# A change to a kernel

A Trainium2 kernel in raw Bass. Each change is traced through the code before it is run; then its result is given, and at the end why.

## The inputs

From the reference program:

~~~python
kernel_name = 'mk_vit_tower_cls_d1_tok_img512_r4_086c2f'
~~~

The reference program's inputs, by name, type and shape:

~~~text
x: float32 [64, 2, 104, 104]
cls_tok: float32 [1, 1, 128]
L0_tok_gamma: float32 [10, 104, 104]
L0_tok_beta: float32 [10, 104, 104]
L0_tok_W: float32 [128, 10, 8, 8]
L0_tok_b: float32 [128]
L0_attn_Wq: float32 [128, 128]
L0_attn_Wk: float32 [128, 128]
L0_attn_Wv: float32 [128, 128]
L0_attn_memory0: float32 [128, 128]
L0_ffn_W: float32 [7, 160, 160]
L0_ffn_b: float32 [7, 160]
~~~

## The kernel

This version passes the check below. Parts that the changes do not touch are left out, as marked.

~~~python
from contextlib import ExitStack
import concourse.bass as bass
from concourse import mybir
F32 = mybir.dt.float32
F32R = mybir.dt.float32r
ALU = mybir.AluOpType
ACT = mybir.ActivationFunctionType
AX = mybir.AxisListType
P = 128
B = 64
E = 128
S = 104
HALF = 4
N = S // (2 * HALF)
PATCHES = N * N
SHIFTS = 5
LR = 0.01
LN_EPS = 1e-5
TOK_EPS = 1e-7
PIXELS = 2 * SHIFTS * S * S
TILES = (PATCHES + 1) // 2
PER_GROUP = 4
GROUPS = (TILES + PER_GROUP - 1) // PER_GROUP
TOKENS = 2 * PER_GROUP
COLS = TOKENS * B
EARLY = 5
WARM = 14
EARLY_SHIFTS = 2
LEAD = 2
START = -LEAD * PER_GROUP
CONV_END = 71
ROW_SLOTS = 4
ROW = (N + N + 1) * B
RING = 2 * N
G_SLOTS = 10
VALUE_SLOTS = 8
STATE_SLOTS = 8
H_SLOTS = 5
H2_SLOTS = 4
OUT_SLOTS = 3
PRODUCTS = 3
TERM_ROWS = PRODUCTS * TOKENS * 2
STAT_CHUNKS = [(0, 16), (16, 16), (32, 20), (52, 16), (68, 16), (84, 8), (92, 12)]
STATS = [(0, 4, "mid", 3), (100, 4, "mid", 3), (0, 4, "edge", 2), (100, 4, "edge", 2),
         (4, 48, "edge", 3), (52, 48, "edge", 3)] + [(4 * q, 4, "mid", 5) for q in range(1, 25)]
WQ, WK, WV, MEM, IDENT, SAME, BIAS, OWN = range(8)
def tokens_of(g):
    return range(TOKENS * g, min(TOKENS * g + TOKENS, PATCHES))
def tiles_of(g):
    return range(PER_GROUP * g, min(PER_GROUP * g + PER_GROUP, TILES))
def pieces(g):
    cuts, out = [tokens_of(g)[0], tokens_of(g)[-1] + 1], []
    cuts[1:1] = [t for t in tokens_of(g)[1:] if t % RING == 0]
    for a, z in zip(cuts, cuts[1:]):
        mid = a + (z - a + 1) // 2 if z - a > 4 else z
        out += [(a, mid - a)] + ([(mid, z - mid)] if mid < z else [])
    return out
def conv_items(g):
    return [(g, s, a, n) for s in range(SHIFTS) for a, n in pieces(g)]
LATE_ITEMS = [item for g in range(EARLY - 1, GROUPS) for item in conv_items(g) if g >= EARLY or item[1] >= EARLY_SHIFTS]
LATE_COST = [n for _, _, _, n in LATE_ITEMS]
FIRST = (6, 3, 2, 1, 1, 1, 1, 1)
def late_item_step(i):
    if i < sum(FIRST):
        return START + next(k for k in range(len(FIRST)) if i < sum(FIRST[:k + 1]))
    return int(sum(LATE_COST[sum(FIRST):i]) / sum(LATE_COST[sum(FIRST):]) * CONV_END)
ITEM_STEPS = [late_item_step(i) for i in range(len(LATE_ITEMS))]
GROUP_STEP = {g: max(st for (gi, _, _, _), st in zip(LATE_ITEMS, ITEM_STEPS) if gi == g) for g in range(EARLY - 1, GROUPS)}
def last_group_of_row(r):
    return (N * r + N - 1) // TOKENS
TAIL = PER_GROUP * (GROUPS - 4)
BACK = 4
def sum_step(t):
    return t - t % PER_GROUP + 1 + t % PER_GROUP // 2
def add_step(g):
    return PER_GROUP * g + 2 * PER_GROUP - 1
def affine_step(g):
    return add_step(g) + 1 + PER_GROUP
def finish_step(t):
    return affine_step(t // PER_GROUP) + 1 + t % PER_GROUP
LAST = GROUPS - 2
LAST_TILES = range(PER_GROUP * LAST, TILES)
EARLY_ROWS = 4
BY_SCALAR = ((2, 4), (3, 4))
def pool_scales(r, s):
    return SHIFTS * (r - 1) + s + 1 - len([at for at in BY_SCALAR if at <= (r, s)])
FIRST_SCALES = (-7, -5, -4, -3, -2)
def scale_step(r, s):
    if r == EARLY_ROWS:
        return FIRST_SCALES[s]
    g = last_group_of_row(r - 2)
    steps = [st for (gi, si, _, _), st in zip(LATE_ITEMS, ITEM_STEPS) if gi == g and si == s]
    return 1 + max(steps)
LATE_SCALES = [(r, s, scale_step(r, s)) for r in range(EARLY_ROWS, N) for s in range(SHIFTS)]
def tower(nc, x_rows, x_windows, first_offsets, first_gamma, gamma, beta, weight, smalls, cls_tok, out, parked):
    with ExitStack() as ctx:
        def sb(name, shape, dtype=F32):
            return ctx.enter_context(nc.sbuf_tensor(name, shape, dtype))
        def pb(name):
            return ctx.enter_context(nc.psum_tensor(name, [P, 512], F32))
        def sem(name):
            return ctx.enter_context(nc.semaphore(name))
        images = sb("images", [P, S, S])
        rows = sb("rows", [P, ROW_SLOTS, 2 * N + 1, B])
        gam = sb("gam", [P, SHIFTS, PATCHES])
        gam_first = sb("gam_first", [P, SHIFTS, N])
        bet = sb("bet", [P, SHIFTS, PATCHES])
        wt = sb("wt", [P, SHIFTS, E])
        small = sb("small", [P, 8, E])
        scaled = sb("scaled", [P, SHIFTS, RING, B])
        g_t = sb("g_t", [P, G_SLOTS, COLS])
        g_high = sb("g_high", [P, 2, COLS], F32R)
# ... lines 113 to 117 left out
        terms = sb("terms", [P, GROUPS, E], F32R)
        term_parts = sb("term_parts", [P, 2, 2, 2, E], F32R)
# ... lines 120 to 122 left out
        zeros = sb("zeros", [P, E])
        ones = sb("ones", [P, E])
# ... lines 125 to 159 left out
        turn_ps = pb("turn")
# ... lines 161 to 164 left out
        second_ps = pb("second_ps")
# ... lines 166 to 178 left out
        first_offsets_in = sem("first_offsets_in")
        row_in = [sem(f"row_in{i}") for i in range(ROW_SLOTS)]
        images_in = [sem(f"images_in{i}") for i in range(len(STAT_CHUNKS))]
        terms_parked = sem("terms_parked")
        terms_in = sem("terms_in")
# ... lines 184 to 187 left out
        zeros_ready = sem("zeros_ready")
# ... lines 189 to 199 left out
        table_low_ready = sem("table_low_ready")
# ... lines 201 to 211 left out
        scaled_first = sem("scaled_first")
        scaled_rows = sem("scaled_rows")
        scaled_by_scalar = sem("scaled_by_scalar")
        conv_step = sem("conv_step")
        group_done = sem("group_done")
        g_ready = sem("g_ready")
        early_terms = sem("early_terms")
# ... lines 219 to 243 left out
        def tile_no(t):
            return t + 2
        def states_to(t):
            return 1 + 2 * (t + 1)
        def gain_of(t):
            return ln2_gain[:, ln2_col(t):ln2_col(t) + 1]
        def shift_of(t):
            return ln2_shift[:, ln2_col(t):ln2_col(t) + 1]
        def out_bank(g):
            return {LAST - 1: conv_ps[0], LAST: conv_ps[1], LAST + 1: vr_ps}.get(g, out_ps)
        def turn_bank(g):
            return turn_ps if g <= LAST else conv_ps[0]
        def vr_bank(t):
            return turn_ps if t >= TAIL + PER_GROUP and t % 2 else vr_ps
        def rho_of(t):
            return last_rstd[:, t - LAST_TILES[0]:t - LAST_TILES[0] + 1] if t in LAST_TILES else rstd[
                :, t // PER_GROUP, t % PER_GROUP:t % PER_GROUP + 1]
        def high_of(g):
            return last_high[:] if g > LAST else g_high[:, g % 2, 0:len(tiles_of(g)) * E]
        def low_of(g):
            return last_low[:] if g > LAST else g_low[:, g % 2, 0:len(tiles_of(g)) * E]
        def ln2_tiles(g):
            return LAST_TILES if g == LAST else tiles_of(g)
        def ln2_part(buf, g):
            return buf[:, g + BACK, PER_GROUP:PER_GROUP + len(ln2_tiles(g)) + (g == 0)]
        def banks_of(t):
            g = t // PER_GROUP
            if g == LAST - 1:
                return conv_ps[0], conv_ps[1]
            return (turn_ps, None) if g > LAST else (first_ps, second_ps)
        def ln2_col(t):
            return t if t < PER_GROUP else t + 1
        def ln2_cols(g):
            return ln2_col(ln2_tiles(g)[0]), ln2_col(ln2_tiles(g)[-1]) + (2 if g == 0 else 1)
        def wait_scaled(eng, s, a, n):
            last = (a + n - 1) // N
            if a // N == 0:
                eng.wait_ge(scaled_first, s + 1)
            if (last, s) in BY_SCALAR:
                eng.wait_ge(scaled_by_scalar, BY_SCALAR.index((last, s)) + 1)
            elif last > 0:
                eng.wait_ge(scaled_rows, pool_scales(last, s))
        def wait_group(eng, g):
            if g < EARLY:
                eng.wait_ge(g_whole, g + 1)
            else:
                eng.wait_ge(g_ready, g + 1)
        def tile_of(buf, slots, t):
            at = (t % PER_GROUP) * E
            return buf[t // PER_GROUP % slots][:, at:at + E]
        def scale_shift(eng, r, s):
            offsets = (r if s < 3 else r - 1) % ROW_SLOTS
            right = N + (s - 1) % 2
            window = rows[:, r % ROW_SLOTS, 0:N] if s == 0 else rows[:, offsets, right:right + N]
            gains = (gam_first[:, s] if r == 0 else gam[:, s, r * N:r * N + N]).unsqueeze(2).to_broadcast([P, N, B])
            at = r % 2 * N
            return eng.tensor_tensor(scaled[:, s, at:at + N], window, gains, ALU.mult)
        block = ctx.enter_context(nc.Block())
        @block.sync
        def _(sp):
            def load_row(r):
                if r >= ROW_SLOTS:
                    sp.wait_ge(scaled_rows, pool_scales(r - 3, SHIFTS - 1))
                    sp.wait_ge(scaled_by_scalar, len([at for at in BY_SCALAR if at[0] <= r - 3]))
                sp.dma_start(rows[:, r % ROW_SLOTS], x_windows[:, r]).then_inc(row_in[r % ROW_SLOTS], 16)
            def load_images(i):
                row, count = STAT_CHUNKS[i]
                sp.dma_start(images[:, row:row + count], x_rows[:, row:row + count]).then_inc(images_in[i], 16)
            def store(g):
                sp.wait_ge(result_ready, g + 1)
                count = len(tiles_of(g))
                block_of = result[g % OUT_SLOTS].rearrange("p (k e) -> p k e", e=E)
                for half in range(2):
                    sp.dma_start(out[:, bass.ds(1 + TOKENS * g + half, count, 2)],
                                 block_of[half * B:half * B + B, 0:count]).then_inc(stored[g % OUT_SLOTS], 16)
            sp.dma_start(gam_first[:], first_gamma).then_inc(first_gamma_in, 16)
            sp.dma_start(rows[:, 0, 0:N], x_windows[:, 0, 0:N]).then_inc(row_in[0], 16)
            sp.dma_start(wt[:], weight).then_inc(weight_in, 16)
            sp.dma_start(rows[:, 0, N:2 * N + 1], x_windows[:, 0, N:2 * N + 1]).then_inc(first_right_in, 16)
            sp.dma_start(rows[:, ROW_SLOTS - 1, N:2 * N + 1], first_offsets).then_inc(first_offsets_in, 16)
            sp.dma_start(gam[:], gamma).then_inc(gamma_in, 16)
            sp.dma_start(bet[:], beta).then_inc(beta_in, 16)
            sp.dma_start(small[:], smalls).then_inc(small_in, 16)
            load_row(1)
            load_images(0)
            load_images(1)
            load_images(2)
            load_row(2)
            load_images(3)
            load_images(4)
            sp.wait_ge(scaled_first, SHIFTS)
            load_row(3)
            load_images(5)
            load_images(6)
            sp.wait_ge(terms_zero, 1)
            sp.wait_ge(terms_parked, 32)
            full = PATCHES // TOKENS
            for prod, part in enumerate((0, 1, 0)):
                at, src = prod * 2 * TOKENS, parked[0:full * TOKENS, :, part].rearrange("(g j) k e -> (j k) g e", j=TOKENS)
                sp.dma_start(terms[at:at + 2 * TOKENS, 0:full].bitcast(F32), src).then_inc(terms_in, 16)
                sp.dma_start(terms[at:at + 2, full].bitcast(F32), parked[full * TOKENS, :, part]).then_inc(terms_in, 16)
            load_row(4)
            next_row = 5
            for t in range(START, TAIL):
                while next_row < N and (next_row - 3 < EARLY_ROWS or scale_step(next_row - 3, SHIFTS - 1) < t):
# ... lines 349 to 370 left out
        def _(pe):
            def conv(item):
# ... lines 373 to 379 left out
                if a + n == tokens_of(g)[-1] + 1:
                    last.then_inc(conv_step, 1)
                    if s == SHIFTS - 1 and g >= EARLY:
                        cols = len(tokens_of(g)) * B
                        pe.matmul(conv_ps[g % 2][:, 0:cols], terms[:, g], own_scales[:, 0:cols], start=False, stop=True,
                                  skip_group_check=True).then_inc(group_done, 1)
            def conv_shifts(g, a, z):
                for item in conv_items(g):
                    if a <= item[1] < z:
                        conv(item)
            def late_conv(t, half):
                share = [i for i, st in enumerate(ITEM_STEPS) if st == t]
                mid = (len(share) + 1) // 2
                for i in share[:mid] if half == 0 else share[mid:]:
                    conv(LATE_ITEMS[i])
            def early(g):
                if g > 0:
                    pe.wait_ge(g_whole, g)
                    pe.wait_ge(h_ready, g)
                pe.matmul(turn_ps[:, 0:COLS], terms[:, g], own_scales[:], start=True, stop=True).then_inc(early_terms, 1)
# ... lines 400 to 438 left out
            def step(t):
                g, i = t // PER_GROUP, t % PER_GROUP
                if t == START:
                    late_conv(t, 0)
                if i == 0 and g + LEAD < GROUPS:
                    turn(g + LEAD)
                if t > START:
                    late_conv(t, 0)
                if t + PER_GROUP >= 0:
                    vr(t + PER_GROUP)
                if i == 1 and g + LEAD + 1 < EARLY:
                    early(g + LEAD + 1)
                late_conv(t, 1)
                if i == 0 and g >= 0:
                    if g > 0:
                        pe.wait_ge(state_ready, states_to(t - 1))
                    products(g)
                    if g > 0:
                        pe.wait_ge(h2_ready, tile_no(t - PER_GROUP - 1))
                        reads(g - 1)
            def tail():
                g = TAIL // PER_GROUP
                turn(LAST)
                turn(LAST + 1)
                pe.wait_ge(state_ready, states_to(TAIL - 1))
                products(g)
                vr(TAIL + 4)
                pe.wait_ge(h_ready, LAST + 1)
                vr(TAIL + 5)
                pe.wait_ge(h2_ready, tile_no(TAIL - PER_GROUP - 1))
                reads(g - 1)
                vr(TAIL + 6)
                vr(TAIL + 7)
                pe.wait_ge(h_ready, GROUPS)
                products(g + 1)
                vr(TAIL + 8)
                vr(TAIL + 9)
                pe.wait_ge(h2_ready, tile_no(TAIL - 1))
                reads(g)
                vr(TAIL + 10)
                vr(TAIL + 11)
                vr(TAIL + 12)
                pe.wait_ge(state_ready, states_to(TAIL + 3))
                products(LAST)
                products(LAST + 1)
                pe.wait_ge(state_ready, states_to(TAIL + 7))
                reads(g + 1)
                reads(LAST)
                reads(LAST + 1)
# ... lines 488 to 493 left out
            pe.wait_ge(gamma_in, 16)
            pe.wait_ge(beta_in, 16)
            pe.wait_ge(ones_ready, 1)
            for blk, ps in enumerate((turn_ps, second_ps)):
                count = P if blk == 0 else PATCHES - P
                for kind, table in enumerate((bet, gam)):
                    for s in range(SHIFTS):
                        last = pe.matmul(ps[0:count, kind * E:kind * E + E], table[:, s, blk * P:blk * P + count],
                                         wt[:, s], start=(kind == 0 and s == 0), stop=(kind == 1 and s == SHIFTS - 1),
                                         skip_group_check=True)
                    if kind == 0:
                        pe.matmul(ps[0:count, 0:E], ones[:, 0:count], small[:, BIAS], start=False, stop=False,
                                  skip_group_check=True)
                last.then_inc(tables_done, 1)
            pe.wait_ge(centered, 3)
            pe.matmul(out_ps[:, 0:E], wk_c[:], wq_c[:], start=True, stop=True, skip_group_check=True)
# ... lines 510 to 513 left out
            pe.wait_ge(cls_t_ready, 1)
            pe.wait_ge(w_vr_ready, 2)
            pe.matmul(vr_ps[:, 0:2 * E], cls_t[:], w_vr[:], start=True, stop=True).then_inc(vr_done, 1)
            conv_shifts(2, 0, SHIFTS)
            pe.wait_ge(vr_ready, 1)
            pe.matmul(first_ps[:, 0:E], values[:, VALUE_SLOTS - 1, 0], values[:, VALUE_SLOTS - 1, 1], start=False,
                      stop=True, skip_group_check=True).then_inc(cls_state_done, 1)
            conv_shifts(3, 0, 4)
            pe.wait_ge(sums_ready, 2)
            pe.wait_ge(w_low_ready, 1)
            pe.matmul(out_ps[:, 2 * E:2 * E + 2], small[:, SAME], sums[:], start=True,
                      stop=True).then_inc(image_sums_done, 1)
            conv_shifts(3, 4, SHIFTS)
            conv_shifts(EARLY - 1, 0, EARLY_SHIFTS)
            pe.wait_ge(scale_cols_ready, 1)
            pe.matmul(out_ps[:, 0:B], scale_cols[:], small[:, IDENT, 0:B], start=True,
                      stop=True).then_inc(scale_rows_done, 1)
            pe.wait_ge(own_scales_ready, 1)
            pe.wait_ge(state_ready, 1)
            pe.matmul(out_ps[:, 0:E], cls_t[:], state[:, STATE_SLOTS - 1, 1], start=True,
                      stop=True).then_inc(out_done, 1)
            pe.wait_ge(terms_in, 16 * 2 * PRODUCTS)
            pe.wait_ge(table_low_ready, 2)
            early(0)
            for t in range(START, TAIL):
                step(t)
            tail()
        @block.scalar
        def _(act):
            def group_out(g):
                cols = len(tokens_of(g)) * B
                if g < EARLY:
                    act.wait_ge(conv_step, SHIFTS * (g + 1))
                else:
                    act.wait_ge(group_done, g - EARLY + 1)
                if g >= G_SLOTS:
                    act.wait_ge(out_done, tile_no(tiles_of(g - G_SLOTS)[-1]))
                act.copy(g_t[:, g % G_SLOTS, 0:cols], conv_ps[g % 2][:, 0:cols]).then_inc(g_ready, 1)
            def scale_here(r, s):
                act.wait_ge(row_in[r % ROW_SLOTS], 16)
                act.wait_ge(gamma_in, 16)
                act.wait_ge(conv_step, SHIFTS * last_group_of_row(r - 2) + s + 1)
                offsets = (r if s < 3 else r - 1) % ROW_SLOTS
                right = N + (s - 1) % 2
                for j in range(N):
                    last = act.activation(scaled[:, s, r % 2 * N + j], rows[:, offsets, right + j], ACT.Identity,
                                          scale=gam[:, s, r * N + j:r * N + j + 1])
                last.then_inc(scaled_by_scalar, 1)
            def high(g):
                wait_group(act, g)
                if 2 <= g <= LAST:
                    act.wait_ge(vr_done, tile_no(tiles_of(g - 2)[-1]))
                act.copy(high_of(g), g_t[:, g % G_SLOTS, 0:len(tiles_of(g)) * E]).then_inc(high_ready, 1)
# ... lines 567 to 585 left out
            def finish_next(t):
                last = finish(t)
                if t % PER_GROUP == PER_GROUP - 1:
                    last.then_inc(result_ready, 1)
            def finish_cls():
                act.wait_ge(ln2_affine_ready, 1)
                act.activation(cls_result[:], cls_h2[:], ACT.Identity, scale=ln2_gain[:, PER_GROUP:PER_GROUP + 1],
                               bias=ln2_shift[:, PER_GROUP:PER_GROUP + 1])
            def step(t):
                g, i = t // PER_GROUP, t % PER_GROUP
                if i == 0 and g + LEAD < GROUPS:
                    high(g + LEAD)
                if t < 0 and i == 0:
                    rows_out(g + LEAD)
                if t + PER_GROUP >= 0:
                    values_out(t + PER_GROUP)
                if t >= 0 and i == 0 and g + LEAD < GROUPS:
                    rows_out(g + LEAD)
                if t == finish_step(0):
                    finish_cls()
                for k in range(TILES):
                    if finish_step(k) == t:
                        finish_next(k)
                for done, st in GROUP_STEP.items():
                    if st == t:
                        group_out(done)
            def tail():
                rows_out(LAST)
                values_out(TAIL + 4)
                high(LAST)
                rows_out(LAST + 1)
                values_out(TAIL + 5)
                high(LAST + 1)
                values_out(TAIL + 6)
                values_out(TAIL + 7)
                for t in range(TAIL - 13, TAIL - 6):
                    finish_next(t)
                for t in LAST_TILES:
                    values_out(t)
                for t in range(TAIL - 6, LAST_TILES[0]):
                    finish_next(t)
                finish(TILES - 1).then_inc(result_ready, 1)
                act.wait_ge(stored[LAST % OUT_SLOTS], 32 * (LAST // OUT_SLOTS))
                finish(TILES - 2).then_inc(result_ready, 1)
                act.wait_ge(result_ready, LAST + 2)
                act.wait_ge(last_three_ready, 1)
                act.dma_start(out[:, bass.ds(2 + TOKENS * LAST, PER_GROUP, 2)],
                              result[LAST % OUT_SLOTS].rearrange("p (k e) -> p k e", e=E)[B:P]).then_inc(last_stored, 16)
            act.dma_start(cls_col[:], cls_tok.rearrange("(e o) -> e o", o=1)).then_inc(cls_in, 16)
            act.dma_start(cls_h[B:P], cls_tok.partition_broadcast(B)).then_inc(cls_in, 16)
            act.wait_ge(zeros_ready, 1)
            act.copy(terms[:], zeros[:].unsqueeze(1).to_broadcast([P, GROUPS, E])).then_inc(terms_zero, 1)
            act.wait_ge(cls_in, 32)
            act.wait_ge(cls_padded, 1)
            act.copy(cls_t[:, B:P], cls_col[:].to_broadcast([P, B])).then_inc(cls_t_ready, 1)
            act.wait_ge(small_in, 16)
            act.wait_ge(ones_ready, 1)
# ... lines 643 to 664 left out
            act.wait_ge(rho_ready, 1)
            act.activation(values[:, VALUE_SLOTS - 1].rearrange("p a e -> p (a e)"), vr_ps[:, 0:2 * E], ACT.Identity,
                           scale=cls_rho[:]).then_inc(vr_ready, 1)
            scale_here(2, 4)
            group_out(2)
            act.wait_ge(cls_state_done, 1)
            act.copy(state[:, STATE_SLOTS - 1, 1], first_ps[:, 0:E]).then_inc(state_ready, 1)
            group_out(3)
            act.wait_ge(image_power_ready, 1)
            act.copy(scale_cols[:, 0:TERM_ROWS].rearrange("p (r k) -> p r k", k=2),
                     moments[:, 5:7].unsqueeze(1).to_broadcast([P, TERM_ROWS // 2, 2])).then_inc(scale_cols_ready, 1)
            scale_here(3, 4)
            for t in range(START, TAIL):
                step(t)
            tail()
        @block.vector
        def _(dve):
            def whole(g):
                dve.wait_ge(early_terms, g + 1)
                dve.wait_ge(g_ready, g + 1)
                dve.tensor_tensor(g_t[:, g % G_SLOTS], turn_ps[:, 0:COLS], g_t[:, g % G_SLOTS],
                                  ALU.add).then_inc(g_whole, 1)
# ... lines 687 to 724 left out
            def ln2_stats_of(t):
                dve.wait_ge(h2_ready, tile_no(t))
                dve.bn_stats(ln2_stats[:, ln2_col(t)], tile_of(h2, H2_SLOTS, t)).then_inc(ln2_stats_ready, 1)
            def add_cls():
                dve.wait_ge(out_done, 1)
                dve.scalar_tensor_tensor(cls_h2[B:P], out_ps[B:P, 0:E], cls_rho[B:P], cls_h[B:P], ALU.mult,
                                         ALU.add).then_inc(h2_ready, 1)
            def cls_stats():
                dve.wait_ge(h2_ready, 1)
                dve.bn_stats(ln2_stats[:, PER_GROUP], cls_h2[:]).then_inc(ln2_stats_ready, 1)
            def group_stats(g):
                for t in tiles_of(g):
                    ln2_stats_of(t)
# ... lines 738 to 743 left out
            def ln2_variance(g):
                a, z = ln2_cols(g)
                dve.wait_ge(ln2_mv_ready, g + 1)
                dve.tensor_scalar(ln2_part(var, g), ln2_mv[:, a:z, 1], LN_EPS, None, ALU.add).then_inc(ln2_var_ready, 1)
# ... lines 748 to 756 left out
            def step(t):
                g, i = t // PER_GROUP, t % PER_GROUP
                ahead = g + LEAD
                fresh = [] if ahead >= GROUPS else list(tiles_of(ahead)[0:3] if i == 1 else tiles_of(ahead)[3:] if i == 2 else [])
                for k in range(TILES):
                    if sum_step(k) == t:
                        first_state(k)
                        if fresh:
                            ln1_stats_of(fresh.pop(0))
                        if k < TILES - 1:
                            second_state(k)
                        if fresh:
                            ln1_stats_of(fresh.pop(0))
                for k in fresh:
                    ln1_stats_of(k)
                if t == -3:
                    add_cls()
                if t == -2:
                    cls_stats()
                for k in range(GROUPS):
                    if add_step(k) == t - 1:
                        group_stats(k)
                for k in range(GROUPS):
                    if add_step(k) == t:
                        for m in tiles_of(k):
                            add_out(m)
                for k in range(GROUPS):
                    if add_step(k) == t - 1:
                        ln2_moments(k)
                        ln2_variance(k)
                if i == 2 and ahead < GROUPS:
                    ln1_moments(tiles_of(ahead))
                    ln1_variance(tiles_of(ahead), var[:, ahead, 0:PER_GROUP])
                if i == 2 and ahead + 1 < EARLY:
                    whole(ahead + 1)
                for k in range(GROUPS):
                    if affine_step(k) == t:
                        ln2_affine(k)
# ... lines 795 to 879 left out
            dve.memset(ones[:], 1.0)
            dve.memset(var[:], 1.0)
            dve.memset(unit, 1.0)
            dve.memset(powers[:, 10:11], LN_EPS)
            dve.memset(powers[:, 11:12], -1.0 / E).then_inc(ones_ready, 1)
            dve.wait_ge(first_gamma_in, 16)
            dve.wait_ge(row_in[0], 16)
            for s in range(SHIFTS):
                if s == 1:
                    dve.wait_ge(first_right_in, 16)
                if s == 3:
                    dve.wait_ge(first_offsets_in, 16)
                scale_shift(dve, 0, s).then_inc(scaled_first, 1)
            dve.wait_ge(small_in, 16)
            for i, w in enumerate((WQ, WK)):
                dve.bn_stats(w_stats[:, i], small[:, w]).then_inc(weight_stats_done, 1)
            dve.wait_ge(weight_stats_done, 2)
            for i in range(2):
# ... lines 898 to 903 left out
            dve.bn_aggr(ln1_mv[:, 0], ln1_stats[:, 0]).then_inc(ln1_mv_ready, 1)
            dve.wait_ge(ln1_mv_ready, 1)
            dve.tensor_scalar(cls_var[:], ln1_mv[:, 0, 1:2], LN_EPS, None, ALU.add).then_inc(ln1_var_ready, 1)
            for i, (row, count) in enumerate(STAT_CHUNKS):
                dve.wait_ge(images_in[i], 16)
                for j, (first, n, cols, _) in enumerate(STATS):
                    if row <= first + n - 1 < row + count:
# ... lines 911 to 954 left out
            dve.wait_ge(scale_parts_step, 2)
            dve.tensor_tensor(own_scales[:].rearrange("p (j b) -> p j b", b=B),
                              scale_rows.unsqueeze(1).to_broadcast([P, TOKENS, B]),
                              small[:, OWN, 0:TOKENS].unsqueeze(2).to_broadcast([P, TOKENS, B]),
                              ALU.mult).then_inc(own_scales_ready, 1)
            whole(0)
            for t in range(START, TAIL):
# ... lines 962 to 964 left out
        def _(pool):
# ... lines 966 to 971 left out
            def low(g):
                pool.wait_ge(high_ready, g + 1)
                pool.tensor_tensor(low_of(g), g_t[:, g % G_SLOTS, 0:len(tiles_of(g)) * E], high_of(g),
                                   ALU.subtract).then_inc(low_ready, 1)
# ... lines 976 to 982 left out
            def ln2_power(g):
                pool.wait_ge(ln2_var_ready, g + 1)
                pool.tensor_tensor(ln2_part(rstd, g), ln2_part(var, g), powers[:, 0:len(ln2_tiles(g))],
                                   ALU.pow).then_inc(ln2_rstd_ready, 1)
            def step(t):
                g, i = t // PER_GROUP, t % PER_GROUP
                if i == 0 and g + LEAD < GROUPS:
                    low(g + LEAD)
                if i == 3 and g + LEAD < GROUPS:
                    power(g + LEAD)
                for r, s, st in LATE_SCALES:
                    if st == t:
                        scale(r, s)
            def tail():
                ln2_power(LAST - 4)
                low(LAST)
                low(LAST + 1)
                pool.wait_ge(ln1_var_ready, LAST + 2)
                pool.tensor_tensor(last_rstd[:], last_var[:], powers[:, 0:PER_GROUP + 1], ALU.pow).then_inc(rho_ready, 1)
                for g in range(LAST - 3, LAST + 1):
                    ln2_power(g)
            pool.memset(powers[:, 0:9], -0.5)
            pool.memset(powers[:, 9:10], 0.5).then_inc(consts_ready, 1)
            for a, z in ((0, 2), (2, 4), (4, 6), (6, len(STATS))):
                _, n_rows, cols, w = STATS[a]
                count = n_rows * (S - 2 * HALF if cols == "mid" else 2 * HALF)
                pool.memset(stat_w[:, 0, 2 * a:2 * z], float(w * count // 2))
                last = pool.memset(stat_w[:, 1, 2 * a:2 * z], float(w))
            last.then_inc(consts_ready, 1)
            pool.wait_ge(gamma_in, 16)
            for r in range(1, EARLY_ROWS):
                for s in range(SHIFTS):
                    if r == 2 and s == 0:
                        pool.wait_ge(consts_ready, 2)
                        pool.wait_ge(ln1_var_ready, 1)
                        pool.tensor_tensor(cls_rho[:], cls_var[:], powers[:, 0:1], ALU.pow).then_inc(rho_ready, 1)
                    if r == EARLY_ROWS - 1 and s == 2:
                        pool.wait_ge(image_var_ready, 1)
                        pool.tensor_tensor(moments[:, 4:6], moments[:, 3:4].to_broadcast([P, 2]), powers[:, 8:10],
                                           ALU.pow).then_inc(image_power_ready, 1)
# ... lines 1023 to 1027 left out
def kernel(x, cls_tok, L0_tok_gamma, L0_tok_beta, L0_tok_W, L0_tok_b, L0_attn_Wq, L0_attn_Wk, L0_attn_Wv,
# ... lines 1029 to 1032 left out
    def windows(a):
        m = a.shape[0]
        a = a.reshape(m, 2, N, 2, HALF, N, 2, HALF)
        return a.transpose(3, 6, 1, 4, 7, 0, 2, 5).reshape(P, m, N, N)
    x, gamma, beta, w = (np.asarray(a) for a in (x, L0_tok_gamma, L0_tok_beta, L0_tok_W))
    patches = windows(x).transpose(0, 2, 3, 1)
    offsets = np.zeros((P, N + 1, N + 1, B), np.float32)
    for a in range(2):
        for b in range(2):
            q, src = 32 * (2 * a + b), 32 * (2 * (1 - a) + (1 - b))
            offsets[q:q + 32, 1 - a:1 - a + N, 1 - b:1 - b + N] = patches[src:src + 32]
    smalls = np.zeros((P, 8, E), np.float32)
    smalls[:, WQ], smalls[:, WK] = np.asarray(L0_attn_Wq), np.asarray(L0_attn_Wk)
    smalls[:, WV], smalls[:, MEM] = np.asarray(L0_attn_Wv).T, np.asarray(L0_attn_memory0).T
    smalls[:, IDENT] = np.eye(P)
    smalls[:, SAME] = np.kron(np.eye(B), np.ones((2, 1)))[:, list(range(B)) * 2]
    smalls[0, BIAS] = np.asarray(L0_tok_b)
    smalls[0:TERM_ROWS, OWN, 0:TOKENS] = np.tile(np.repeat(np.eye(TOKENS), 2, axis=0), (PRODUCTS, 1))
    arrays = {
        "x_rows": x.reshape(P, S, S),
        "x_windows": np.concatenate([patches, offsets[:, 1:]], axis=2),
        "first_offsets": offsets[:, 0],
        "first_gamma": windows(gamma.reshape(SHIFTS, 2, S, S))[:, :, 0],
        "gamma": windows(gamma.reshape(SHIFTS, 2, S, S)).reshape(P, SHIFTS, PATCHES),
        "beta": windows(beta.reshape(SHIFTS, 2, S, S)).reshape(P, SHIFTS, PATCHES),
        "weight": w.reshape(E, SHIFTS, 2, 2, HALF, 2, HALF).transpose(3, 5, 2, 4, 6, 1, 0).reshape(P, SHIFTS, E),
        "smalls": smalls,
        "cls_tok": np.asarray(cls_tok).reshape(E),
    }
    nc = bacc.Bacc("TRN2", target_bir_lowering=False, num_devices=1)
    in_map, args = {}, []
    for name, a in arrays.items():
        in_map[name] = np.ascontiguousarray(a)
        args.append(nc.dram_tensor(name, in_map[name].shape, F32, kind="ExternalInput").ap())
    args.append(nc.dram_tensor("out", (B, PATCHES + 1, E), F32, kind="ExternalOutput").ap())
    args.append(nc.dram_tensor("parked", (PATCHES, 2, 2, E), F32, kind="Internal").ap())
# ... lines 1069 to 1071 left out
~~~

## The check

Each version is built for the chip and then run in the instruction-level simulator with its race detector on. The run must end, and the outputs must be finite and agree with the reference within bounds. A version can fail by a data race, a semaphore race, a deadlock, NaN or inf, wrong values, a read of memory that it has not written, or a refusal by the build. The simulator fills memory that was never written with NaN and refuses most reads of bytes that still belong to an earlier tile.

## Change 1, to the kernel above

~~~diff
--- before.py
+++ after.py
@@ -25,7 +25,6 @@
 COLS = TOKENS * B
 EARLY = 5
 WARM = 14
-EARLY_SHIFTS = 2
 LEAD = 2
 START = -LEAD * PER_GROUP
 CONV_END = 71
@@ -40,10 +39,10 @@
 OUT_SLOTS = 3
 PRODUCTS = 3
 TERM_ROWS = PRODUCTS * TOKENS * 2
-STAT_CHUNKS = [(0, 16), (16, 16), (32, 20), (52, 16), (68, 16), (84, 8), (92, 12)]
+STAT_CHUNKS = [(0, 16), (16, 16), (32, 20), (52, 16), (68, 16), (84, 12), (96, 8)]
 STATS = [(0, 4, "mid", 3), (100, 4, "mid", 3), (0, 4, "edge", 2), (100, 4, "edge", 2),
-         (4, 48, "edge", 3), (52, 48, "edge", 3)] + [(4 * q, 4, "mid", 5) for q in range(1, 25)]
-WQ, WK, WV, MEM, IDENT, SAME, BIAS, OWN = range(8)
+         (4, 48, "edge", 3), (52, 44, "edge", 3), (96, 4, "edge", 3)] + [(4 * q, 4, "mid", 5) for q in range(1, 25)]
+WQ, WK, WV, MEM, IDENT, SAME = range(6)
 def tokens_of(g):
     return range(TOKENS * g, min(TOKENS * g + TOKENS, PATCHES))
 def tiles_of(g):
@@ -57,15 +56,15 @@
     return out
 def conv_items(g):
     return [(g, s, a, n) for s in range(SHIFTS) for a, n in pieces(g)]
-LATE_ITEMS = [item for g in range(EARLY - 1, GROUPS) for item in conv_items(g) if g >= EARLY or item[1] >= EARLY_SHIFTS]
+LATE_ITEMS = [item for g in range(EARLY, GROUPS) for item in conv_items(g)]
 LATE_COST = [n for _, _, _, n in LATE_ITEMS]
-FIRST = (6, 3, 2, 1, 1, 1, 1, 1)
+FIRST = (2, 2, 1, 1, 1, 1, 1, 1)
 def late_item_step(i):
     if i < sum(FIRST):
         return START + next(k for k in range(len(FIRST)) if i < sum(FIRST[:k + 1]))
     return int(sum(LATE_COST[sum(FIRST):i]) / sum(LATE_COST[sum(FIRST):]) * CONV_END)
 ITEM_STEPS = [late_item_step(i) for i in range(len(LATE_ITEMS))]
-GROUP_STEP = {g: max(st for (gi, _, _, _), st in zip(LATE_ITEMS, ITEM_STEPS) if gi == g) for g in range(EARLY - 1, GROUPS)}
+GROUP_STEP = {g: max(st for (gi, _, _, _), st in zip(LATE_ITEMS, ITEM_STEPS) if gi == g) for g in range(EARLY, GROUPS)}
 def last_group_of_row(r):
     return (N * r + N - 1) // TOKENS
 TAIL = PER_GROUP * (GROUPS - 4)
@@ -81,7 +80,9 @@
 LAST = GROUPS - 2
 LAST_TILES = range(PER_GROUP * LAST, TILES)
 EARLY_ROWS = 4
-BY_SCALAR = ((2, 4), (3, 4))
+BY_SCALAR = ((2, 4),)
+EARLY_TOKENS = TOKENS * EARLY
+CORNER = 3 * N
 def pool_scales(r, s):
     return SHIFTS * (r - 1) + s + 1 - len([at for at in BY_SCALAR if at <= (r, s)])
 FIRST_SCALES = (-7, -5, -4, -3, -2)
@@ -92,7 +93,8 @@
     steps = [st for (gi, si, _, _), st in zip(LATE_ITEMS, ITEM_STEPS) if gi == g and si == s]
     return 1 + max(steps)
 LATE_SCALES = [(r, s, scale_step(r, s)) for r in range(EARLY_ROWS, N) for s in range(SHIFTS)]
-def tower(nc, x_rows, x_windows, first_offsets, first_gamma, gamma, beta, weight, smalls, cls_tok, out, parked):
+def tower(nc, x_rows, x_windows, first_offsets, first_gamma, gamma, beta, weight, smalls, bias, owners, cls_tok,
+          out, parked):
     with ExitStack() as ctx:
         def sb(name, shape, dtype=F32):
             return ctx.enter_context(nc.sbuf_tensor(name, shape, dtype))
@@ -106,7 +108,10 @@
         gam_first = sb("gam_first", [P, SHIFTS, N])
         bet = sb("bet", [P, SHIFTS, PATCHES])
         wt = sb("wt", [P, SHIFTS, E])
-        small = sb("small", [P, 8, E])
+        small = sb("small", [P, 6, E])
+        own = sb("own", [P, TOKENS])
+        bias_row = sb("bias_row", [P, E])
+        picks = sb("picks", [EARLY_TOKENS, EARLY, 2, 2, TERM_ROWS], F32R)
         scaled = sb("scaled", [P, SHIFTS, RING, B])
         g_t = sb("g_t", [P, G_SLOTS, COLS])
         g_high = sb("g_high", [P, 2, COLS], F32R)
@@ -212,6 +217,12 @@
         scaled_first = sem("scaled_first")
         scaled_rows = sem("scaled_rows")
         scaled_by_scalar = sem("scaled_by_scalar")
+        corner_scaled = sem("corner_scaled")
+        owners_in = sem("owners_in")
+        owners_zero = sem("owners_zero")
+        picks_ready = sem("picks_ready")
+        picked = sem("picked")
+        early_rows_ready = sem("early_rows_ready")
         conv_step = sem("conv_step")
         group_done = sem("group_done")
         g_ready = sem("g_ready")
@@ -279,6 +290,9 @@
             last = (a + n - 1) // N
             if a // N == 0:
                 eng.wait_ge(scaled_first, s + 1)
+            if a + n - 1 == CORNER:
+                eng.wait_ge(corner_scaled, s + 1)
+                last -= 1
             if (last, s) in BY_SCALAR:
                 eng.wait_ge(scaled_by_scalar, BY_SCALAR.index((last, s)) + 1)
             elif last > 0:
@@ -295,9 +309,11 @@
             offsets = (r if s < 3 else r - 1) % ROW_SLOTS
             right = N + (s - 1) % 2
             window = rows[:, r % ROW_SLOTS, 0:N] if s == 0 else rows[:, offsets, right:right + N]
-            gains = (gam_first[:, s] if r == 0 else gam[:, s, r * N:r * N + N]).unsqueeze(2).to_broadcast([P, N, B])
+            skip = 1 if r * N == CORNER else 0
+            gains = gam_first[:, s] if r == 0 else gam[:, s, r * N + skip:r * N + N]
             at = r % 2 * N
-            return eng.tensor_tensor(scaled[:, s, at:at + N], window, gains, ALU.mult)
+            return eng.tensor_tensor(scaled[:, s, at + skip:at + N], window[:, skip:N],
+                                     gains.unsqueeze(2).to_broadcast([P, N - skip, B]), ALU.mult)
         block = ctx.enter_context(nc.Block())
         @block.sync
         def _(sp):
@@ -305,6 +321,8 @@
                 if r >= ROW_SLOTS:
                     sp.wait_ge(scaled_rows, pool_scales(r - 3, SHIFTS - 1))
                     sp.wait_ge(scaled_by_scalar, len([at for at in BY_SCALAR if at[0] <= r - 3]))
+                    if r - 3 >= CORNER // N:
+                        sp.wait_ge(corner_scaled, SHIFTS)
                 sp.dma_start(rows[:, r % ROW_SLOTS], x_windows[:, r]).then_inc(row_in[r % ROW_SLOTS], 16)
             def load_images(i):
                 row, count = STAT_CHUNKS[i]
@@ -320,7 +338,7 @@
             sp.dma_start(rows[:, 0, 0:N], x_windows[:, 0, 0:N]).then_inc(row_in[0], 16)
             sp.dma_start(wt[:], weight).then_inc(weight_in, 16)
             sp.dma_start(rows[:, 0, N:2 * N + 1], x_windows[:, 0, N:2 * N + 1]).then_inc(first_right_in, 16)
-            sp.dma_start(rows[:, ROW_SLOTS - 1, N:2 * N + 1], first_offsets).then_inc(first_offsets_in, 16)
+            sp.dma_start(rows[B:P, ROW_SLOTS - 1, N:2 * N + 1], first_offsets).then_inc(first_offsets_in, 16)
             sp.dma_start(gam[:], gamma).then_inc(gamma_in, 16)
             sp.dma_start(bet[:], beta).then_inc(beta_in, 16)
             sp.dma_start(small[:], smalls).then_inc(small_in, 16)
@@ -331,18 +349,18 @@
             load_row(2)
             load_images(3)
             load_images(4)
+            load_images(5)
+            load_images(6)
             sp.wait_ge(scaled_first, SHIFTS)
             load_row(3)
-            load_images(5)
-            load_images(6)
+            load_row(4)
             sp.wait_ge(terms_zero, 1)
             sp.wait_ge(terms_parked, 32)
             full = PATCHES // TOKENS
             for prod, part in enumerate((0, 1, 0)):
-                at, src = prod * 2 * TOKENS, parked[0:full * TOKENS, :, part].rearrange("(g j) k e -> (j k) g e", j=TOKENS)
-                sp.dma_start(terms[at:at + 2 * TOKENS, 0:full].bitcast(F32), src).then_inc(terms_in, 16)
+                at, src = prod * 2 * TOKENS, parked[EARLY_TOKENS:full * TOKENS, :, part].rearrange("(g j) k e -> (j k) g e", j=TOKENS)
+                sp.dma_start(terms[at:at + 2 * TOKENS, EARLY:full].bitcast(F32), src).then_inc(terms_in, 16)
                 sp.dma_start(terms[at:at + 2, full].bitcast(F32), parked[full * TOKENS, :, part]).then_inc(terms_in, 16)
-            load_row(4)
             next_row = 5
             for t in range(START, TAIL):
                 while next_row < N and (next_row - 3 < EARLY_ROWS or scale_step(next_row - 3, SHIFTS - 1) < t):
@@ -380,6 +398,7 @@
                 if a + n == tokens_of(g)[-1] + 1:
                     last.then_inc(conv_step, 1)
                     if s == SHIFTS - 1 and g >= EARLY:
+                        pe.wait_ge(terms_in, 16 * 2 * PRODUCTS)
                         cols = len(tokens_of(g)) * B
                         pe.matmul(conv_ps[g % 2][:, 0:cols], terms[:, g], own_scales[:, 0:cols], start=False, stop=True,
                                   skip_group_check=True).then_inc(group_done, 1)
@@ -494,6 +513,7 @@
             pe.wait_ge(gamma_in, 16)
             pe.wait_ge(beta_in, 16)
             pe.wait_ge(ones_ready, 1)
+            pe.wait_ge(owners_in, 32)
             for blk, ps in enumerate((turn_ps, second_ps)):
                 count = P if blk == 0 else PATCHES - P
                 for kind, table in enumerate((bet, gam)):
@@ -502,7 +522,7 @@
                                          wt[:, s], start=(kind == 0 and s == 0), stop=(kind == 1 and s == SHIFTS - 1),
                                          skip_group_check=True)
                     if kind == 0:
-                        pe.matmul(ps[0:count, 0:E], ones[:, 0:count], small[:, BIAS], start=False, stop=False,
+                        pe.matmul(ps[0:count, 0:E], ones[:, 0:count], bias_row[:], start=False, stop=False,
                                   skip_group_check=True)
                 last.then_inc(tables_done, 1)
             pe.wait_ge(centered, 3)
@@ -514,6 +534,16 @@
             pe.wait_ge(cls_t_ready, 1)
             pe.wait_ge(w_vr_ready, 2)
             pe.matmul(vr_ps[:, 0:2 * E], cls_t[:], w_vr[:], start=True, stop=True).then_inc(vr_done, 1)
+            pe.wait_ge(table_low_ready, 2)
+            pe.wait_ge(picks_ready, 2)
+            for g in range(EARLY):
+                to = turn_ps[0:TERM_ROWS, g * E:g * E + E] if g < PER_GROUP else second_ps[0:TERM_ROWS, 0:E]
+                for kind in range(2):
+                    for part in range(2):
+                        last = pe.matmul(to, picks[:, g, kind, part],
+                                         term_parts[0:EARLY_TOKENS, 0, kind, part], start=(kind == 0 and part == 0),
+                                         stop=(kind == 1 and part == 1), skip_group_check=True)
+            last.then_inc(picked, 1)
             conv_shifts(2, 0, SHIFTS)
             pe.wait_ge(vr_ready, 1)
             pe.matmul(first_ps[:, 0:E], values[:, VALUE_SLOTS - 1, 0], values[:, VALUE_SLOTS - 1, 1], start=False,
@@ -524,17 +554,18 @@
             pe.matmul(out_ps[:, 2 * E:2 * E + 2], small[:, SAME], sums[:], start=True,
                       stop=True).then_inc(image_sums_done, 1)
             conv_shifts(3, 4, SHIFTS)
-            conv_shifts(EARLY - 1, 0, EARLY_SHIFTS)
+            conv_shifts(EARLY - 1, 0, 2)
             pe.wait_ge(scale_cols_ready, 1)
             pe.matmul(out_ps[:, 0:B], scale_cols[:], small[:, IDENT, 0:B], start=True,
                       stop=True).then_inc(scale_rows_done, 1)
+            conv_shifts(EARLY - 1, 2, 4)
             pe.wait_ge(own_scales_ready, 1)
+            pe.wait_ge(early_rows_ready, 1)
+            early(0)
+            conv_shifts(EARLY - 1, 4, SHIFTS)
             pe.wait_ge(state_ready, 1)
             pe.matmul(out_ps[:, 0:E], cls_t[:], state[:, STATE_SLOTS - 1, 1], start=True,
                       stop=True).then_inc(out_done, 1)
-            pe.wait_ge(terms_in, 16 * 2 * PRODUCTS)
-            pe.wait_ge(table_low_ready, 2)
-            early(0)
             for t in range(START, TAIL):
                 step(t)
             tail()
@@ -549,15 +580,17 @@
                 if g >= G_SLOTS:
                     act.wait_ge(out_done, tile_no(tiles_of(g - G_SLOTS)[-1]))
                 act.copy(g_t[:, g % G_SLOTS, 0:cols], conv_ps[g % 2][:, 0:cols]).then_inc(g_ready, 1)
+            def scale_token(t, s):
+                r, j = t // N, t % N
+                window = rows[:, r % ROW_SLOTS, j] if s == 0 else rows[
+                    :, (r if s < 3 else r - 1) % ROW_SLOTS, N + (s - 1) % 2 + j]
+                return act.activation(scaled[:, s, t % RING], window, ACT.Identity, scale=gam[:, s, t:t + 1])
             def scale_here(r, s):
                 act.wait_ge(row_in[r % ROW_SLOTS], 16)
                 act.wait_ge(gamma_in, 16)
                 act.wait_ge(conv_step, SHIFTS * last_group_of_row(r - 2) + s + 1)
-                offsets = (r if s < 3 else r - 1) % ROW_SLOTS
-                right = N + (s - 1) % 2
                 for j in range(N):
-                    last = act.activation(scaled[:, s, r % 2 * N + j], rows[:, offsets, right + j], ACT.Identity,
-                                          scale=gam[:, s, r * N + j:r * N + j + 1])
+                    last = scale_token(r * N + j, s)
                 last.then_inc(scaled_by_scalar, 1)
             def high(g):
                 wait_group(act, g)
@@ -633,6 +666,9 @@
                               result[LAST % OUT_SLOTS].rearrange("p (k e) -> p k e", e=E)[B:P]).then_inc(last_stored, 16)
             act.dma_start(cls_col[:], cls_tok.rearrange("(e o) -> e o", o=1)).then_inc(cls_in, 16)
             act.dma_start(cls_h[B:P], cls_tok.partition_broadcast(B)).then_inc(cls_in, 16)
+            act.wait_ge(owners_zero, 1)
+            act.dma_start(own[0:TERM_ROWS], owners).then_inc(owners_in, 16)
+            act.dma_start(bias_row[0:1], bias.unsqueeze(0)).then_inc(owners_in, 16)
             act.wait_ge(zeros_ready, 1)
             act.copy(terms[:], zeros[:].unsqueeze(1).to_broadcast([P, GROUPS, E])).then_inc(terms_zero, 1)
             act.wait_ge(cls_in, 32)
@@ -665,15 +701,22 @@
             act.wait_ge(rho_ready, 1)
             act.activation(values[:, VALUE_SLOTS - 1].rearrange("p a e -> p (a e)"), vr_ps[:, 0:2 * E], ACT.Identity,
                            scale=cls_rho[:]).then_inc(vr_ready, 1)
+            act.wait_ge(picked, 1)
+            act.copy(terms[0:TERM_ROWS, 0:PER_GROUP], turn_ps[0:TERM_ROWS].rearrange("p (g e) -> p g e", e=E))
+            act.copy(terms[0:TERM_ROWS, PER_GROUP], second_ps[0:TERM_ROWS, 0:E]).then_inc(early_rows_ready, 1)
             scale_here(2, 4)
             group_out(2)
             act.wait_ge(cls_state_done, 1)
             act.copy(state[:, STATE_SLOTS - 1, 1], first_ps[:, 0:E]).then_inc(state_ready, 1)
+            act.wait_ge(row_in[CORNER // N], 16)
+            for s in range(SHIFTS):
+                act.wait_ge(conv_step, SHIFTS * last_group_of_row(0) + s + 1)
+                scale_token(CORNER, s).then_inc(corner_scaled, 1)
             group_out(3)
             act.wait_ge(image_power_ready, 1)
             act.copy(scale_cols[:, 0:TERM_ROWS].rearrange("p (r k) -> p r k", k=2),
                      moments[:, 5:7].unsqueeze(1).to_broadcast([P, TERM_ROWS // 2, 2])).then_inc(scale_cols_ready, 1)
-            scale_here(3, 4)
+            group_out(4)
             for t in range(START, TAIL):
                 step(t)
             tail()
@@ -880,8 +923,14 @@
             dve.memset(ones[:], 1.0)
             dve.memset(var[:], 1.0)
             dve.memset(unit, 1.0)
+            dve.memset(own[:], 0.0)
+            dve.memset(bias_row[:], 0.0).then_inc(owners_zero, 1)
             dve.memset(powers[:, 10:11], LN_EPS)
             dve.memset(powers[:, 11:12], -1.0 / E).then_inc(ones_ready, 1)
+            dve.wait_ge(zeros_ready, 1)
+            dve.tensor_copy(picks[:].rearrange("p g k a r -> p (g k a) r"), zeros[0:EARLY_TOKENS, 0:TERM_ROWS].unsqueeze(
+                1).to_broadcast([EARLY_TOKENS, 4 * EARLY, TERM_ROWS])).then_inc(picks_ready, 1)
+            dve.memset(rows[0:B, ROW_SLOTS - 1, N:2 * N + 1], 0.0)
             dve.wait_ge(first_gamma_in, 16)
             dve.wait_ge(row_in[0], 16)
             for s in range(SHIFTS):
@@ -904,6 +953,13 @@
             dve.bn_aggr(ln1_mv[:, 0], ln1_stats[:, 0]).then_inc(ln1_mv_ready, 1)
             dve.wait_ge(ln1_mv_ready, 1)
             dve.tensor_scalar(cls_var[:], ln1_mv[:, 0, 1:2], LN_EPS, None, ALU.add).then_inc(ln1_var_ready, 1)
+            dve.wait_ge(picks_ready, 1)
+            for kind in range(2):
+                for prod, part in enumerate((0, 1, 0)):
+                    at = prod * 2 * TOKENS + kind
+                    last = dve.tensor_copy(picks[:, :, kind, part, at:at + 2 * TOKENS - 1:2],
+                                           small[0:EARLY_TOKENS, IDENT, 0:EARLY_TOKENS].rearrange("p (g j) -> p g j", j=TOKENS))
+            last.then_inc(picks_ready, 1)
             for i, (row, count) in enumerate(STAT_CHUNKS):
                 dve.wait_ge(images_in[i], 16)
                 for j, (first, n, cols, _) in enumerate(STATS):
@@ -955,7 +1011,7 @@
             dve.wait_ge(scale_parts_step, 2)
             dve.tensor_tensor(own_scales[:].rearrange("p (j b) -> p j b", b=B),
                               scale_rows.unsqueeze(1).to_broadcast([P, TOKENS, B]),
-                              small[:, OWN, 0:TOKENS].unsqueeze(2).to_broadcast([P, TOKENS, B]),
+                              own[:].unsqueeze(2).to_broadcast([P, TOKENS, B]),
                               ALU.mult).then_inc(own_scales_ready, 1)
             whole(0)
             for t in range(START, TAIL):
@@ -1003,7 +1059,7 @@
                     ln2_power(g)
             pool.memset(powers[:, 0:9], -0.5)
             pool.memset(powers[:, 9:10], 0.5).then_inc(consts_ready, 1)
-            for a, z in ((0, 2), (2, 4), (4, 6), (6, len(STATS))):
+            for a, z in ((0, 2), (2, 4), (4, 5), (5, 6), (6, 7), (7, len(STATS))):
                 _, n_rows, cols, w = STATS[a]
                 count = n_rows * (S - 2 * HALF if cols == "mid" else 2 * HALF)
                 pool.memset(stat_w[:, 0, 2 * a:2 * z], float(w * count // 2))
@@ -1016,7 +1072,7 @@
                         pool.wait_ge(consts_ready, 2)
                         pool.wait_ge(ln1_var_ready, 1)
                         pool.tensor_tensor(cls_rho[:], cls_var[:], powers[:, 0:1], ALU.pow).then_inc(rho_ready, 1)
-                    if r == EARLY_ROWS - 1 and s == 2:
+                    if r == EARLY_ROWS - 1 and s == 1:
                         pool.wait_ge(image_var_ready, 1)
                         pool.tensor_tensor(moments[:, 4:6], moments[:, 3:4].to_broadcast([P, 2]), powers[:, 8:10],
                                            ALU.pow).then_inc(image_power_ready, 1)
@@ -1041,22 +1097,22 @@
         for b in range(2):
             q, src = 32 * (2 * a + b), 32 * (2 * (1 - a) + (1 - b))
             offsets[q:q + 32, 1 - a:1 - a + N, 1 - b:1 - b + N] = patches[src:src + 32]
-    smalls = np.zeros((P, 8, E), np.float32)
+    smalls = np.zeros((P, 6, E), np.float32)
     smalls[:, WQ], smalls[:, WK] = np.asarray(L0_attn_Wq), np.asarray(L0_attn_Wk)
     smalls[:, WV], smalls[:, MEM] = np.asarray(L0_attn_Wv).T, np.asarray(L0_attn_memory0).T
     smalls[:, IDENT] = np.eye(P)
     smalls[:, SAME] = np.kron(np.eye(B), np.ones((2, 1)))[:, list(range(B)) * 2]
-    smalls[0, BIAS] = np.asarray(L0_tok_b)
-    smalls[0:TERM_ROWS, OWN, 0:TOKENS] = np.tile(np.repeat(np.eye(TOKENS), 2, axis=0), (PRODUCTS, 1))
     arrays = {
         "x_rows": x.reshape(P, S, S),
         "x_windows": np.concatenate([patches, offsets[:, 1:]], axis=2),
-        "first_offsets": offsets[:, 0],
+        "first_offsets": offsets[B:, 0],
         "first_gamma": windows(gamma.reshape(SHIFTS, 2, S, S))[:, :, 0],
         "gamma": windows(gamma.reshape(SHIFTS, 2, S, S)).reshape(P, SHIFTS, PATCHES),
         "beta": windows(beta.reshape(SHIFTS, 2, S, S)).reshape(P, SHIFTS, PATCHES),
         "weight": w.reshape(E, SHIFTS, 2, 2, HALF, 2, HALF).transpose(3, 5, 2, 4, 6, 1, 0).reshape(P, SHIFTS, E),
         "smalls": smalls,
+        "bias": np.asarray(L0_tok_b).reshape(E),
+        "owners": np.tile(np.repeat(np.eye(TOKENS, dtype=np.float32), 2, axis=0), (PRODUCTS, 1)),
         "cls_tok": np.asarray(cls_tok).reshape(E),
     }
     nc = bacc.Bacc("TRN2", target_bir_lowering=False, num_devices=1)
~~~

### Trace

1. The diff, in order.
- Constants: `EARLY_SHIFTS` goes; `STAT_CHUNKS`, `STATS` (30 to 31 entries), `small` planes (8 to 6), `LATE_ITEMS`, `FIRST`, `GROUP_STEP`, `BY_SCALAR`, `CORNER = 39`.
- New buffers `own`, `bias_row`, `picks`; six semaphores.
- `wait_scaled` and `scale_shift` treat token 39 apart.
- SP: `load_row` wait, half-height `first_offsets`, load order, `terms` only from group 5.
- PE: `owners_in`, `terms_in` inside `conv`, `picks` matmuls into `turn_ps`/`second_ps`, `early(0)` moved.
- ACT: `scale_token`, two small DMAs, `terms` copies, corner, `group_out(4)`.
- DVE: memsets of `own`, `bias_row` and half of `rows` slot 3; `picks` built; `own` read.
- Pool: weight ranges, place of the image power. Host: arrays.

2. Sizes. N=13, PATCHES=169, TILES=85, GROUPS=22, RING=26, EARLY_TOKENS=40, TERM_ROWS=48. `picks` takes 5*2*2*48*4 = 3840 bytes, `own` 32, `bias_row` 512; `small` shrinks by 1024. Net growth of these is 3360 bytes. Many allocations are left out, so a total cannot be formed.

3. Statistics. (52,44) ends at row 95, in chunk (84,12). (96,4) ends at 99, in (96,8). Edge rows 4..99 remain covered once. The weight ranges give 48, 44 and 4 rows separate counts, and `(7, 31)` starts at the mid entries. Closed.

4. Does group 4 get its operands? Its pieces are (32,4) and (36,4). The second ends at 39, so PE waits `corner_scaled >= s+1`, and `last` becomes 2: `scaled_by_scalar >= 1` for s=4, else `scaled_rows`. Token 39 uses ring slot 13, held by token 13 of group 1. ACT waits `conv_step >= 5+s+1`, which is group 1, shift s. Pool writes slots 14..25 for row 3. Later writers of slot 13 are token 65's, after group 6. Closed.

5. Can a row slot be reloaded under the corner read? The corner reads slot 3, and slot 2 for s=3,4. `load_row(6)` and `load_row(7)` have r-3 >= 3 and wait `corner_scaled >= 5`. The same wait keeps row 7's increment behind ACT's `row_in[3] >= 16`. `load_row(4)` waits `scaled_rows >= 5`, the last row 1 scale that reads slot 0. Closed.

6. `picks` arithmetic. For kind=1, prod=2, `at`=33 and the slice 33:48:2 has 8 entries. Output [40,5,8] matches identity [40,40] split as (g j). Row prod*16+2j+kind selects token 8g+j with part 0,1,0, the layout the old DMA gave. Each matmul has K=40, M=48, 128 columns.
Four accumulations share `turn_ps`. The Trainium skill's PSUM page says a `first_mm` clears bits for the bank but not data. Each group of four matmuls ends before the next starts, so finished columns stay. Group 4 uses `second_ps`. Values close.

7. Orders around those banks. PE waits `table_low_ready >= 2` and `picks_ready >= 2`; ACT waits `picked`, which is on the last matmul. PE waits `early_rows_ready` before `early(0)` reuses `turn_ps`. The two ACT copies share one increment on the second, in a FIFO engine. SP now writes groups 5..21 of `terms`; ACT writes 0..4. Disjoint. The producers of `table_low_ready` are left out.

8. `terms_in` in `conv`. The wait stands before the first late terms matmul (group 5, s=4). SP posts 6*16 = 96, the waited value. `FIRST` sums to 10, exactly group 5's items, at steps -8..-1. `group_out(4)` is called before the loop, and group 5 at step -1. PE posts group 4's last `conv_step` after `early(0)`, whose own-scale inputs ACT has already supplied. Pool's scale (3,0) needs `conv_step >= 16`, produced before PE's `sums_ready` wait. No printed cycle.

9. `own` and `bias_row`. DVE zeroes both, and the second memset posts `owners_zero`; ACT waits, then issues two DMAs to `owners_in`, 32 in all. PE waits 32 before using `bias_row`. DVE reads `own` after the scale chain, which PE feeds after that wait; DVE's direct wait in that chain is left out. Argument order smalls, bias, owners, cls_tok agrees with the dictionary.

10. The top half of slot 3. The old DMA filled all 128 partitions and posted `first_offsets_in`. Now the DMA writes `rows[B:P, ROW_SLOTS - 1, N:2 * N + 1]`, shape [64,14,64], and DVE issues `dve.memset(rows[0:B, ROW_SLOTS - 1, N:2 * N + 1], 0.0)`. The host's offsets for partitions 0..63 have row 0 zero, so the intended value is right.
What orders the memset before its reader? `scale_shift(dve, 0, 3)` has offsets slot (0-1)%4 = 3 and reads elements 13..25 across all partitions; s=4 reads 14..26.

11. The waits between are `first_gamma_in`, `row_in[0]`, `first_right_in` and `first_offsets_in`. SP issues all four DMAs at its start with no preceding wait, so none implies the memset has completed. The memset has no `then_inc`. The preceding `picks_ready` increment covers earlier work only. Shifts 0, 1 and 2 increment `scaled_first`, but DVE does not wait on it before s=3.

12. Does DVE's own order close this? The Vector page of the Trainium skill warns that the per-op drain does not make a same-engine read-after-write safe; it also records that a semaphore or one intervening DVE op removed the stale read when measured. Three scales intervene, so the silicon value would likely be zero. A detector that orders accesses by completion semaphores would still see an unordered pair. The kernel follows that discipline elsewhere: `ln1_mv_ready` between `bn_aggr` and its reader, `h2_ready` in `cls_stats`, and `picks_ready` here before the overwrite of `picks`. This access stays open.

13. Reload of slot 3: `load_row(3)` waits `scaled_first >= 5`, incremented by DVE work after the memset. That side closes.

14. Weighing. Corner, `picks`, `terms`, statistics and loading close in the printed lines. The one new read whose writer has no completion wait is row 0, shift 3, over partitions 0..63 of slot 3. The structure repeats on every schedule, so the forecast is a race report there, met before any output. The doubt is whether the intervening DVE operations are counted as ordering. Space and the hidden table chain are lesser doubts.

Verdict before the run: it fails with a data race (chance of passing: 39 in 100).

### Result

The version failed with a data race.

~~~text
RaceCondition: Single-core race (core 0)
READ(rows) without proper synchronization with prior op WRITE(rows) which is DVE instruction #14, but this READ is only synchronized with DVE instructions through #1.
Prior Instruction I-2553 : DVE Memset out=[dt.float32@rows_set+6016:[[6912, 64], [1, 896]]] mode=Const constant=0 
Current Instruction I-2561 : DVE TensorTensor wait:S[first_offsets_in]>=16 out=[dt.float32@scaled_set+4992:[[8320, 128], [1, 832]]] in=[dt.float32@rows_set+6016:[[6912, 128], [1, 832]], dt.float32@gam_first_set+39:[[65, 128], [1, 13], [0, 64]]] op=AluOpType.mult  update:S[scaled_first]++1
~~~

## Trying a fix

Steps 10 to 12 already found it: Memset I-2553, DVE instruction #14, over 64 partitions of `rows`, is read by I-2561, shift 3. That read waits only `first_offsets_in`, while DVE is synchronized through #1. A completion increment and wait must join the pair.

~~~diff
--- before.py
+++ after.py
@@ -183,4 +183,5 @@
         beta_in = sem("beta_in")
         first_offsets_in = sem("first_offsets_in")
+        top_zero = sem("top_zero")
         row_in = [sem(f"row_in{i}") for i in range(ROW_SLOTS)]
         images_in = [sem(f"images_in{i}") for i in range(len(STAT_CHUNKS))]
@@ -931,5 +932,5 @@
             dve.tensor_copy(picks[:].rearrange("p g k a r -> p (g k a) r"), zeros[0:EARLY_TOKENS, 0:TERM_ROWS].unsqueeze(
                 1).to_broadcast([EARLY_TOKENS, 4 * EARLY, TERM_ROWS])).then_inc(picks_ready, 1)
-            dve.memset(rows[0:B, ROW_SLOTS - 1, N:2 * N + 1], 0.0)
+            dve.memset(rows[0:B, ROW_SLOTS - 1, N:2 * N + 1], 0.0).then_inc(top_zero, 1)
             dve.wait_ge(first_gamma_in, 16)
             dve.wait_ge(row_in[0], 16)
@@ -939,4 +940,5 @@
                 if s == 3:
                     dve.wait_ge(first_offsets_in, 16)
+                    dve.wait_ge(top_zero, 1)
                 scale_shift(dve, 0, s).then_inc(scaled_first, 1)
             dve.wait_ge(small_in, 16)
~~~

The memset posts its own semaphore and DVE waits for it before shift 3, so shifts 3 and 4 and, through `scaled_first`, `load_row(3)` follow the zeros. The producer stands earlier in the same stream, so no cycle arises. One more semaphore is allocated, and the total is not printed. The larger risk is a second fault that this early race hid, in the `picks`, corner or `terms` paths, whose printed orders appear closed. Chance of passing: 77 in 100.

The patched version passed the check.

The pass confirms the missing completion wait and shows no further fault in the check; the patched version was not run on a chip. The patch cures the fault with one increment and one wait. It gives up only the freedom to start shift 3 before the memset completes. All parts of the change remain, and the printed lines show no other place to mend.

## Why change 1 failed

The message supplies the deciding rule: on DVE a same-engine read also needs a wait or an explicit drain that covers its writer's completion. Before the change one DMA wrote all 128 partitions, so `first_offsets_in` covered everything the read touched in `rows`.

The Trainium skill's VectorE page says the drain alone makes no same-engine read-after-write safe, yet records that one intervening DVE op removed the measured stale reads. Three scales intervene here, so a stale read on a chip is unlikely, but the measured cases were other pairs of instructions and give no guarantee for this one.

The trace in hindsight. The forecast was right by the right cause. Steps 10 to 12 decided it.

Step 14 is false in "The one new read whose writer has no completion wait is row 0, shift 3": shift 4 reads elements 14..26 of the same slot, memset in 13..26, also without such a wait, so there are two reads.

The result settles the doubt named in step 14: the intervening DVE operations do not count as ordering for the detector. The patched version's pass shows that space and the table chain, whose producers are left out (step 7), cause no failure in the check. Step 9 left DVE's chain to `own` partly open on left-out lines; that also passed. The trace named no second fault, and none showed.

To carry over. When part of a buffer moves from a DMA fill to a memset or another write on the engine that reads it, check that the waits before the reader cover that write's completion as well as the DMA's. Instructions in between on that engine do not order the pair for this detector.
